# A change to a kernel

A Trainium2 kernel in raw Bass. Each change is traced through the code before it is run; then its result is given, and at the end why.

## The inputs

The reference program's inputs, by name, type and shape:

~~~text
x: float32 [128, 128, 512]
adj: bool [128, 128, 128]
L0_gnn_map_w: float32 [512, 512]
L0_gnn_map_b: float32 [512]
L0_gnn_q_w: float32 [512, 512]
L0_gnn_q_b: float32 [512]
L0_gnn_k_w: float32 [512, 512]
L0_gnn_k_b: float32 [512]
L0_gnn_gcn_map_w: float32 [512, 512]
L0_gnn_gcn_map_b: float32 [512]
L0_gnn_gcn_W: float32 [64, 64]
L1_gnn_Wq: float32 [512, 256]
L1_gnn_Wk: float32 [512, 256]
L1_gnn_Wv: float32 [512, 256]
L1_gnn_Wo: float32 [256, 512]
L1_gnn_bo: float32 [512]
~~~

## The kernel

This version passes the check below. Parts that the changes do not touch are left out, as marked.

~~~python
import math
from contextlib import ExitStack
import concourse.bass as bass
from concourse import mybir
F32 = mybir.dt.float32
U32 = mybir.dt.uint32
BF16 = mybir.dt.bfloat16
F16 = mybir.dt.float16
U8 = mybir.dt.uint8
ALU = mybir.AluOpType
ACT = mybir.ActivationFunctionType
AX_X = mybir.AxisListType.X
AX_XY = mybir.AxisListType.XY
RED = bass.bass_isa.ReduceOp
P = 128
UNROLL = 8
NAMED = 14
MAP, MAP_B, GM, QW, KW, L_FIRST = 0, 4, 5, 8, 9, 10
M, M_OUT, V, V_OUT, Q, K, LQ, LK, WO, LV, LV_OUT = range(11)
# ... lines 20 to 27 left out
BOUND_MIN = 1e-30
SQUARE_MIN = 1e-36
HALF_EXPONENT = 2.0 ** 64
EXPONENT = 0x7F800000
# ... lines 32 to 38 stand in the diff
PREP_BANKS = 4
LATE = 2
LATE_UNITS = (
    (-2, "s1a"), (-2, "s1b"), (-2, "wo"), (-2, "lv"), (-1, "lq"), (-1, "lk"), (0, "lv"), (-1, "o1e"), (0, "s1a"), (0, "s1b"),
    (-1, "o1o"), (1, "lq"), (1, "lk"), (-1, "wo"), (2, "s1a"), (2, "s1b"), (1, "o1e"), (1, "o1o"), (0, "wo"), (2, "lv"),
    (1, "wo"), (3, "o1e"), (2, "wo"), (3, "o1o"), (3, "wo"), (4, "wo"),
# ... lines 45 to 47 left out
        self.bank, self.before, self.full, self.last = bank, before, full, last
# ... lines 49 to 82 left out
def wait(engine, sem, count):
    if isinstance(count, int) and count <= 0:
        return
    engine.wait_ge(sem, count)
def settle(engine, sem, loop):
    if loop is not None:
        engine.sem_inc(sem, 1)
# ... lines 90 to 94 left out
def build(nc, x, adj, map_w, map_b, q_w, q_b, k_w, k_b, gcn_map_w, gcn_map_b, gcn_W, Wq, Wk, Wv, Wo, bo, out):
    B, S, D = x.shape
    assert S == P and B % UNROLL == 0
    H = D // gcn_W.shape[0]
    DK = D // H
    C = D // P
# ... lines 101 to 107 left out
    Slot.units = place_units(B)
    with ExitStack() as ctx:
        def sb(name, shape, dt=F32):
            return ctx.enter_context(nc.sbuf_tensor(name, shape, dt))
        def sem(name):
            return ctx.enter_context(nc.semaphore(name))
        w_m = [sb(f"w_m_{s}", [P, C, D], F16) for s in ("hi", "lo")]
        w_q = [sb(f"w_q_{s}", [P, C, D], F16) for s in ("hi", "lo")]
        w_k = [sb(f"w_k_{s}", [P, C, D], F16) for s in ("hi", "lo")]
        w_v = [sb(f"w_v_{s}", [P, C, D], F16) for s in ("hi", "lo")]
# ... lines 118 to 121 left out
        ident = sb("ident", [P, P])
        head_sel = sb("head_sel", [P, C, H], BF16)
        minus_half = sb("minus_half", [P, 2])
        plus_half = sb("plus_half", [P, 2 * H])
# ... lines 126 to 132 stand in the diff
        v_scale = sb("v_scale", [P, 2])
        v_unscale = sb("v_unscale", [P, 2])
        v_unkept = sb("v_unkept", [P, 1])
        y_scale = sb("y_scale", [P, 1])
        col_map_b = sb("col_map_b", [P, C])
        col_qb = sb("col_qb", [P, C])
        col_kb = sb("col_kb", [P, C])
        col_gb = sb("col_gb", [P, C])
# ... lines 141 to 146 left out
        bias_v = sb("bias_v", [P, D])
# ... lines 148 to 150 left out
        xa = sb("xa", [P, 2, D])
# ... lines 152 to 158 left out
        h_hl = sb("h_hl", [P, 2, 2, D], F16)
# ... lines 160 to 168 left out
        q_sb, k_sb = qk_sb[:, 0], qk_sb[:, 1]
        q_hl, k_hl = qk_hl[:, 0], qk_hl[:, 1]
# ... lines 171 to 206 left out
        rstd0 = sb("rstd0", [P, 2])
        shift0 = sb("shift0", [P, 2])
# ... lines 209 to 215 left out
        norm = sb("norm", [P, 2 * H])
# ... lines 217 to 233 left out
        k_in = sem("k_in")
# ... lines 235 to 237 left out
        cols_in = sem("cols_in")
        map_b_in = sem("map_b_in")
# ... lines 240 to 242 left out
        prep_full = sem("prep_full")
# ... lines 244 to 248 left out
        x_in = [sem(f"x_in{i}") for i in range(2)]
# ... lines 250 to 267 left out
        ln0_step = sem("ln0_step")
        h_done = sem("h_done")
# ... lines 270 to 285 left out
        h_hi = sem("h_hi")
# ... lines 287 to 293 left out
        q_hi = sem("q_hi")
# ... lines 295 to 301 left out
        largest_done = sem("largest_done")
        square_sum = sem("square_sum")
        peak_done = sem("peak_done")
        limit_step = sem("limit_step")
# ... lines 306 to 321 left out
        st_q = e_ec[:, :, :, :].rearrange("p a h n -> p (a h n)").rearrange("p (c n) -> p c n", c=C)
        st_k = h1_t[:, :, :, :, :, :].rearrange("p g a s c n -> p (g a s c n)").bitcast(F32).rearrange("p (c n) -> p c n", c=C)
        st_gcn = qk_hl[:, :, :, :, :].rearrange("p a s c n -> p (a s c n)").bitcast(F32).rearrange("p (c n) -> p c n", c=C)
        st_l = [(h1_sb[:, :, :], Wo, w_o, WO),
                (x1[:, 4:6, :].rearrange("p a (c n) -> p (a c) n", c=2), Wq, w_lq, LQ),
# ... lines 327 to 336 stand in the diff
            full = PREP.index((kind, part)) + 1
            if kind == "turn_m":
                return unit_ps[:, part], None, 0, full
            if kind in SMALL:
                return s_ps[:, 0].rearrange("p b n -> p (b n)"), prep_out[0], SMALL.index(kind), full
            place = STAGED.index(kind) * C + part
            bank = (s_ps[:, 1].rearrange("p b n -> p (b n)"), c_ps[:, 0], c_ps[:, 1])[place % 3]
            return bank, prep_out[1 + place % 3], place // 3, full
        block = ctx.enter_context(nc.Block())
        @block.sync
        def _(sp):
            def load_columns(dst, src, loaded):
                for c in range(C):
                    cols = slice(c * P, (c + 1) * P)
                    sp.dma_start(dst[:, :, cols], src[:, cols].rearrange("(c p) n -> p c n", p=P)).then_inc(loaded[c], 16)
# ... lines 352 to 368 stand in the diff
            def turn_o1(s):
                if s.has(-5):
                    sp.wait_ge(o1_lo, s.at(lambda t: t - 5 + 1))
# ... lines 372 to 387 left out
            def turn_p1(s, behind):
                if s.has(-behind):
                    sp.wait_ge(p1_lo, s.at(lambda t: t - behind + 1))
                    settle(sp, settled_sp, s.i)
                    if s.has(-behind - 2):
                        sp.wait_ge(unit_full, s.unit("o1e" if behind == 4 else "o1o", back=1).full)
# ... lines 394 to 397 left out
            def turn_e(s, part, ready):
                if s.has(0):
                    sp.wait_ge(ready, s.at(lambda t: t + 1))
                    settle(sp, settled_sp, s.i)
                    wait(sp, av_full, s.at(lambda t: t if t != B - 1 else t - 1))
# ... lines 403 to 423 left out
            def turn_x(s):
                for a in range(2):
                    if s.has(3 + a):
                        sp.wait_ge(h_lo, s.at(lambda t: t + 3 + a + 1))
                        settle(sp, settled_sp, s.i)
                        if s.has(0):
                            sp.wait_ge(unit_full, s.unit("vb", back=3).full)
                        settle(sp, settled_sp, s.i)
                        sp.dma_start_transpose(h_t[:, (s.n + 3) // 2 % 2, a].rearrange("p s c n -> p (s c) n"),
                                               h_hl[:, a].rearrange("p s n -> p (s n)")).then_inc(h_in, 16)
            def load_x(s):
                for a in range(2):
                    if s.has(5 + a):
# ... lines 437 to 439 left out
                        sp.dma_start(xa[:, a, :], x[s.graph(5 + a)]).then_inc(x_in[a], 16)
# ... lines 441 to 464 left out
            first = Slot(-3, None, B)
# ... lines 466 to 503 left out
            for i in range(2):
                sp.wait_ge(y_out[i], 16 * (B // 2))
        @block.gpsimd
        def _(pool):
            nc.gpsimd.memset(gcn_bd[:, :], 0.0).then_inc(consts, 1)
            nc.gpsimd.memset(ident[:, :], 0.0).then_inc(consts, 1)
# ... lines 510 to 567 left out
            def x_lower(s):
                for a in range(2):
                    if s.has(3 + a):
                        pool.wait_ge(h_hi, s.at(lambda t: t + 3 + a + 1))
                        nc.gpsimd.tensor_tensor(h_hl[:, a, 1, :], xa[:, a, :], h_hl[:, a, 0, :],
                                                ALU.subtract).then_inc(h_lo, 1)
            def q_lower(s, half):
                if s.has(1):
                    pool.wait_ge(q_hi, s.at(lambda t: t + 1 + half + 1))
# ... lines 577 to 598 left out
            def norm_rows(s):
                if s.has(1):
                    u = s.unit("norm")
                    pool.wait_ge(unit_out[u.bank], u.before + 1)
                    nc.gpsimd.tensor_tensor(norm[:, :], sq_sum[:, :], plus_half[:, :], ALU.pow).then_inc(norm_done, 1)
                    if s.has(-1):
                        pool.wait_ge(unit_full, s.unit("nt", back=2).full)
                    pool.wait_ge(norm_done, s.at(lambda t: (t + 1) // 2 + 1))
                    parts = norm_parts[:, 0:P].rearrange("p (a k x) -> p a k x", a=2, k=H)
                    rows = norm[:, :].rearrange("p (a x) -> p a x", a=2)
                    nc.gpsimd.tensor_copy(parts[:, :, 1:4, :], rows.unsqueeze(2).broadcast_to([P, 2, 3, 2 * C])).then_inc(norm_split, 1)
                    pool.wait_ge(norm_split, s.at(lambda t: 2 * ((t + 1) // 2) + 1))
                    nc.gpsimd.tensor_tensor(parts[:, :, 0:5:4, :], rows.unsqueeze(2).broadcast_to([P, 2, 2, 2 * C]),
                                            parts[:, :, 1, :].unsqueeze(2).broadcast_to([P, 2, 2, 2 * C]),
                                            ALU.subtract).then_inc(norm_split, 1)
# ... lines 614 to 630 left out
            def norm_l0(s):
                if s.has(4):
                    before = s.at(lambda t: 4 * ((t + 4) // 2))
                    pool.wait_ge(mv0_done, s.at(lambda t: t + 4 + 2))
                    wait(pool, h_done, s.at(lambda t: t + 4))
                    settle(pool, settled_pool, s.i)
                    nc.gpsimd.tensor_scalar(ve0[:, :], mv0[:, :, 1], LN_EPS, 1.0 / (H_SCALE * H_SCALE), ALU.add, ALU.mult).then_inc(ln0_step, 1)
                    nc.gpsimd.tensor_scalar(nm0[:, :], mv0[:, :, 0], -1.0, None, ALU.mult).then_inc(ln0_step, 1)
                    pool.wait_ge(ln0_step, before + 2)
                    nc.gpsimd.tensor_tensor(rstd0[:, :], ve0[:, :], minus_half[:, 0:2], ALU.pow).then_inc(ln0_step, 1)
                    pool.wait_ge(ln0_step, before + 3)
                    nc.gpsimd.tensor_tensor(shift0[:, :], nm0[:, :], rstd0[:, :], ALU.mult).then_inc(ln0_step, 1)
            def slot(s):
# ... lines 644 to 656 left out
                else:
# ... lines 658 to 666 left out
                    norm_l0(s)
            norm_l0(Slot(-4, None, B))
            x_lower(Slot(-3, None, B))
            pool.wait_ge(consts, 7)
# ... lines 671 to 685 stand in the diff
            h1_lower(a)
            v_lower(a)
            norm_l1(a)
# ... lines 689 to 715 left out
        def _(act):
# ... lines 717 to 724 left out
            def scores_exp(s):
                if s.has(0):
                    wait(act, den_done, s.at(lambda t: t - 1))
                    act.wait_ge(mx_done, s.at(lambda t: t + 1))
                    nc.scalar.activation(neg_mx[:, :], mx[:, :], ACT.Copy, bias=LOG_EXP_SCALE, scale=-SCALE).then_inc(neg_mx_done, 1)
                    act.wait_ge(neg_mx_done, s.at(lambda t: t + 1))
                    exp_rows(e_of(s), neg_mx[:, :], H, e_done, row_sum[:, s.n % 2, :])
            def l1_exp(s, behind):
                if s.has(-behind):
                    b = (s.n - behind) % 2
                    act.wait_ge(lmx_done, s.at(lambda t: t - behind + 1))
                    nc.scalar.activation(neg_lmx[:, b, :], lmx[:, b, :], ACT.Copy, bias=LOG_EXP_SCALE, scale=-SCALE).then_inc(neg_lmx_done, 1)
# ... lines 737 to 740 left out
                    nc.scalar.activation(p1_hl[:, b, 0], p1_sb[:, b], ACT.Copy).then_inc(p1_hi, 1)
            def e_upper(s):
                if s.has(0):
# ... lines 744 to 746 left out
                    nc.scalar.activation(e_hl_of(s)[:, 0], e_of(s)[:, :, :], ACT.Copy).then_inc(e_hi, 1)
            def v_upper(s, name, ahead):
                if s.has(ahead):
                    u = s.unit(name)
                    act.wait_ge(unit_out[u.bank], u.before + 1)
                    wait(act, av_full, s.at(lambda t: t + ahead - 3))
                    nc.scalar.activation(v_sb[:, 0, (s.n + ahead) % 4, :, 0:DK],
                                         v_rows_sb[:, s.n % 2 + ahead - 2, :].rearrange("p (h d) -> p h d", h=H),
                                         ACT.Copy).then_inc(v_hi, 1)
            def lv_upper(s):
                if s.has(-4):
                    u = s.unit("lv")
                    act.wait_ge(unit_full, u.full)
                    if s.has(-7):
                        act.wait_ge(unit_full, s.unit("o1o", back=3).full)
                    r = (s.n - 4) % 4
                    nc.scalar.activation(lv_sb[:, 0, r:r + 2, :, 0:DH],
                                         unit_ps[:, u.bank, :].rearrange("p (a h d) -> p a h d", a=2, h=H1),
                                         ACT.Copy, scale=v_scale[:, 1:2]).then_inc(lv_hi, 1)
            def h1_rows(s):
                if s.has(-1):
# ... lines 768 to 770 left out
                    nc.scalar.activation(h1_sb[:, a, :], x1[:, (s.n - 1) % 8, :], ACT.Relu, bias=shift1[:, 0:1],
                                         scale=rstd1[:, 0:1]).then_inc(h1_done, 1)
            def h1_upper(s):
                if s.has(-1):
# ... lines 775 to 777 left out
                    nc.scalar.activation(h1_hl[:, a, 0, :], h1_sb[:, a, :], ACT.Copy).then_inc(h1_hi, 1)
            def x_rows(s):
                if s.has(3):
                    act.wait_ge(ln0_step, s.at(lambda t: 4 * ((t + 3) // 2 + 1)))
                    for a in range(2):
                        act.wait_ge(x_in[a], s.at(lambda t: 16 * ((t + 3) // 2 + 1)))
                        nc.scalar.activation(xa[:, a, :], xa[:, a, :], ACT.Relu, bias=shift0[:, a:a + 1],
                                             scale=rstd0[:, a:a + 1]).then_inc(h_done, 1)
                    wait(act, h_in, s.at(lambda t: 16 * (t + 3)))
                    for a in range(2):
                        act.wait_ge(h_done, s.at(lambda t: t + 3 + a + 1))
                        nc.scalar.activation(h_hl[:, a, 0, :], xa[:, a, :], ACT.Copy).then_inc(h_hi, 1)
            def o1_upper(s, behind):
                if s.has(-behind):
# ... lines 792 to 794 left out
                    nc.scalar.activation(o_hl[:, 0, :], o1_sb[:, :], ACT.Copy).then_inc(o1_hi, 1)
            def qk_upper(s, name, src, dst, half, done):
                if s.has(1):
                    u = s.unit(f"{name}{2 * half}{2 * half + 1}")
                    act.wait_ge(unit_out[u.bank], u.before + 1)
                    wait(act, s_full, s.at(lambda t: t + 1))
                    c = slice(2 * half, 2 * half + 2)
                    nc.scalar.activation(dst[:, 0, c, :], src[:, c, :], ACT.Copy).then_inc(done, 1)
            def squares(s):
                if s.has(2):
                    u = s.unit("m23")
                    act.wait_ge(unit_out[u.bank], u.before + 1)
                    if s.has(0):
                        act.wait_ge(unit_full, s.unit("norm", back=1).full)
                    nc.scalar.activation(sq_t[:, :, :], m_sb[:, :, :], ACT.Square).then_inc(squared, 1)
            def m_upper(s):
                if s.has(2):
                    b = (s.n + 2) // 2 % 2
                    u = s.unit("m23")
                    act.wait_ge(unit_out[u.bank], u.before + 1)
                    wait(act, c_full, s.at(lambda t: t))
                    nc.scalar.activation(m_hl[:, b, 0], m_sb[:, :, :], ACT.Copy).then_inc(m_hi, 1)
            def lqk_upper(s, name, dst, k):
                if s.has(-3):
# ... lines 819 to 822 left out
                    nc.scalar.activation(dst[:, 0].rearrange("p c n -> p (c n)"), unit_ps[:, u.bank, :], ACT.Copy,
                                         scale=unscale[:, k:k + 1]).then_inc(lqk_hi, 1)
            def slot(s):
                if s.odd:
                    x_rows(s)
                    scores_exp(s)
                    o1_upper(s, 5)
                    qk_upper(s, "q", q_sb, q_hl, 0, q_hi)
                    qk_upper(s, "q", q_sb, q_hl, 1, q_hi)
                    e_upper(s)
                    o1_upper(s, 4)
                    qk_upper(s, "k", k_sb, k_hl, 0, k_hi)
                    lqk_upper(s, "lq", lq_hl, LQ)
                    qk_upper(s, "k", k_sb, k_hl, 1, k_hi)
                    lqk_upper(s, "lk", lk_hl, LK)
                    h1_rows(s)
                    h1_upper(s)
                else:
# ... lines 841 to 851 stand in the diff
                    h1_upper(s)
                    v_upper(s, "vb", 3)
            def split_upper(kind, dst, c, k, scaled):
                ps, _, _, full = prep_at(kind, c)
                act.wait_ge(scale_done, scaled)
                act.wait_ge(prep_full, full)
                nc.scalar.activation(dst[0][:, c, :], ps, ACT.Copy, scale=scale[:, k:k + 1]).then_inc(prep_hi, 1)
            def squares_of(src, n, junk):
                nc.scalar.activation(junk, src, ACT.Square, accum_out=largest[:, n:n + 1]).then_inc(square_sum, 1)
            def l1_weights_upper():
                act.wait_ge(scale_done, 5)
# ... lines 863 to 896 stand in the diff
            over_slots(act, B, slot)
            a, b, c, d, e, f, g = late_slots(B)
            scores_exp(a)
# ... lines 900 to 907 left out
            lqk_upper(b, "lq", lq_hl, LQ)
# ... lines 909 to 928 left out
        def _(dve):
            def scores_mask(s):
                if s.has(0):
                    dve.wait_ge(a_in[s.n % 4], s.at(lambda t: 16 * (t // 4 + 1)))
                    dve.wait_ge(s_full, s.at(lambda t: t + 1))
                    wait(dve, e_lo, s.at(lambda t: t if t != B - 1 else t - 1))
# ... lines 935 to 998 left out
            def v_features(s, name, a):
                if s.has(2 + a):
# ... lines 1001 to 1003 left out
                    nc.vector.scalar_tensor_tensor(out=v_rows_sb[:, a, :], in0=unit_ps[:, u.bank, :], scalar=v_scale[:, 0:1],
                                                   in1=bias_v[:, :], op0=ALU.mult, op1=ALU.add).then_inc(unit_out[u.bank], 1)
# ... lines 1006 to 1023 left out
            def x_stats(s):
                if s.has(4):
                    for a in range(2):
                        dve.wait_ge(x_in[a], s.at(lambda t: 16 * ((t + 4) // 2 + 1)))
                        nc.vector.bn_stats(stats0[:, a, :], xa[:, a, :]).then_inc(stats0_done, 1)
                    wait(dve, ln0_step, s.at(lambda t: 4 * ((t + 4) // 2)))
                    dve.wait_ge(stats0_done, s.at(lambda t: t + 4 + 2))
                    settle(dve, settled_dve, s.i)
                    for a in range(2):
                        nc.vector.bn_aggr(mv0[:, a, :], stats0[:, a, :]).then_inc(mv0_done, 1)
            def o1_rows(s, behind):
                if s.has(-behind):
# ... lines 1036 to 1041 left out
                    nc.vector.tensor_tensor(
                        o1_sb[:, :].rearrange("p (h d) -> p h d", h=H1), o1[:, :, 0:DH],
                        inv_lsum[:, :].unsqueeze(2).broadcast_to([P, H1, DH]), ALU.mult).then_inc(unit_out[u.bank], 1)
# ... lines 1045 to 1104 left out
                                                   in1=ybuf[:, s.n % 2, :], op0=ALU.mult,
                                                   op1=ALU.add).then_inc(unit_out[u.bank], 1)
            def slot(s):
                scores_mask(s)
# ... lines 1109 to 1142 stand in the diff
                    m_features(s, 1)
                    attended(s)
                    result(s)
                    x1_stats(s)
                    v_features(s, "va", 0)
                    x_stats(s)
                    lv_lower(s)
                    square_rest(s)
                    v_features(s, "vb", 1)
            def largest_of(n, src, axis):
                nc.vector.tensor_reduce(largest[:, n:n + 1], src, axis, ALU.max,
                                        apply_absolute_value=True).then_inc(largest_done, 1)
            def peaks(kind, n, k):
                ps, _, _, full = prep_at(kind, 0)
                dve.wait_ge(prep_full, full)
                nc.vector.tensor_reduce(peak[0:n, k:k + 1], ps[0:n, 0:P], AX_X, ALU.max).then_inc(peak_done, 1)
            def tops(kind):
                ps, out, _, full = prep_at(kind, 1)
                dve.wait_ge(prep_full, full)
                return ps[:, P:2 * P], out
            def scales(cols, step):
                dve.wait_ge(limit_step, step)
                nc.vector.reciprocal(scale[:, cols], limit[:, cols]).then_inc(limit_step, 1)
                dve.wait_ge(limit_step, step + 1)
                nc.vector.tensor_scalar(scale[:, cols], scale[:, cols], TOP, None, ALU.mult).then_inc(limit_step, 1)
# ... lines 1168 to 1177 left out
            def root_powers(cols, given, step):
                nc.vector.tensor_scalar(limit[:, cols], given, SQUARE_MIN, None, ALU.max).then_inc(limit_step, 1)
                dve.wait_ge(limit_step, step + 1)
                nc.vector.tensor_scalar(limit[:, cols].bitcast(U32), limit[:, cols].bitcast(U32), 1, EXPONENT,
                                        ALU.logical_shift_right, ALU.bitwise_and).then_inc(limit_step, 1)
                dve.wait_ge(limit_step, step + 2)
                nc.vector.tensor_scalar(limit[:, cols], limit[:, cols], HALF_EXPONENT, None, ALU.mult).then_inc(limit_step, 1)
            def scale_m():
                top, out = tops("top_m")
                nc.vector.tensor_reduce(limit[:, M:M + 1], top[:, 0:C], AX_X, ALU.max).then_inc(limit_step, 1)
                dve.wait_ge(limit_step, 1)
                nc.vector.scalar_tensor_tensor(out=limit[:, M_OUT:M_OUT + 1], in0=limit[:, M:M + 1], scalar=float(D),
                                               in1=top[:, C:C + 1], op0=ALU.mult, op1=ALU.add).then_inc(limit_step, 1)
                powers(slice(M, M_OUT + 1), 2)
                dve.sem_inc(scale_done, 1)
                dve.sem_inc(out, 1)
            def scale_m_out():
                nc.vector.tensor_scalar(m_up[:, :], scale[:, M_OUT:M_OUT + 1], 0.5, None, ALU.mult).then_inc(limit_step, 1)
                nc.vector.tensor_scalar(m_down[:, :], limit[:, M_OUT:M_OUT + 1], 2.0 / TOP, None, ALU.mult).then_inc(limit_step, 1)
                dve.wait_ge(limit_step, 8)
                nc.vector.tensor_tensor(m_factor[:, :], unscale[:, M:M + 1], m_up[:, :], ALU.mult).then_inc(limit_step, 1)
                nc.vector.tensor_scalar(bias_m[:, :], col_map_b[:, :], m_up[:, 0:1], None, ALU.mult).then_inc(limit_step, 1)
                nc.vector.tensor_scalar(least_norm[:, :], m_up[:, :], m_up[:, 0:1], COS_EPS * COS_EPS, ALU.mult,
# ... lines 1201 to 1207 stand in the diff
                                        ALU.mult).then_inc(limit_step, 1)
                nc.vector.tensor_scalar(limit[:, V_OUT:V_OUT + 1], v_top[:, 2:3], v_top[:, 1:2], float(DK), ALU.mult,
                                        ALU.mult).then_inc(limit_step, 1)
                dve.wait_ge(limit_step, 15)
                nc.vector.scalar_tensor_tensor(out=limit[:, V_OUT:V_OUT + 1], in0=limit[:, V:V + 1], scalar=float(D),
                                               in1=limit[:, V_OUT:V_OUT + 1], op0=ALU.mult,
                                               op1=ALU.add).then_inc(limit_step, 1)
                powers(slice(V, V_OUT + 1), 16)
                nc.vector.tensor_tensor(v_scale[:, 0:1], scale[:, V_OUT:V_OUT + 1], unscale[:, V:V + 1],
                                        ALU.mult).then_inc(limit_step, 1)
                nc.vector.tensor_scalar(v_unscale[:, 0:1], limit[:, V_OUT:V_OUT + 1], 1.0 / TOP, None,
                                        ALU.mult).then_inc(limit_step, 1)
                nc.vector.tensor_scalar(v_unkept[:, :], limit[:, V_OUT:V_OUT + 1], -1.0 / TOP, None,
                                        ALU.mult).then_inc(limit_step, 1)
# ... lines 1222 to 1229 stand in the diff
                dve.sem_inc(scale_done, 1)
            def scale_k():
                top, out = tops("top_k")
                root_powers(slice(K, K + 1), top[:, 0:1], 31)
                scales(slice(K, K + 1), 34)
                dve.sem_inc(out, 1)
                nc.vector.tensor_scalar(qk_factor[:, 1:2], limit[:, K:K + 1], m_down[:, 0:1], 1.0 / TOP, ALU.mult,
                                        ALU.mult).then_inc(limit_step, 1)
                dve.wait_ge(limit_step, 38)
                dve.sem_inc(scale_done, 1)
            def tops_l():
                top, out = tops("top_l")
                nc.vector.tensor_copy(l_top[:, :], top[:, 0:4]).then_inc(limit_step, 1)
                dve.wait_ge(limit_step, 39)
                dve.sem_inc(out, 1)
            def scale_l():
                root_powers(slice(LQ, LV + 1), l_top[:, :], 39)
# ... lines 1247 to 1258 left out
                dve.sem_inc(scale_done, 1)
            def split_lower(kind, dst, c, k, n):
                ps, out, _, _ = prep_at(kind, c)
                dve.wait_ge(prep_hi, n + c + 1)
                ins = nc.vector.scalar_tensor_tensor(out=dst[1][:, c, :], in0=ps, scalar=scale[:, k:k + 1],
                                                     in1=dst[0][:, c, :], op0=ALU.mult, op1=ALU.subtract)
                ins.then_inc(out or m_split, 1)
            def l1_weights_lower(n):
                src, _, lw, k = st_l[n]
                dve.wait_ge(lw_hi, n + 1)
                nc.vector.scalar_tensor_tensor(out=lw[1][:, :, :], in0=src, scalar=scale[:, k:k + 1],
                                               in1=lw[0][:, :, :], op0=ALU.mult,
                                               op1=ALU.subtract).then_inc(lw_done, 1)
            early, before_0 = Slot(-2, None, B), Slot(-1, None, B)
            x_stats(Slot(-4, None, B))
            for c in range(C):
                dve.wait_ge(map_in[c], 16)
                largest_of(MAP + c, st_map[:, :, c * P:(c + 1) * P], AX_XY)
            dve.wait_ge(map_b_in, 16)
            largest_of(MAP_B, col_map_b[:, :], AX_X)
            ps, out, _, full = prep_at("turn_gcn")
            dve.wait_ge(prep_full, full)
            nc.vector.tensor_copy(gcn_bd_t[:, :], ps[:, 0:P]).then_inc(out, 1)
# ... lines 1282 to 1322 stand in the diff
            dve.wait_ge(ones_in, ONES)
            threshold_rows(before_0)
            dve.wait_ge(ones_in, ONES)
            over_slots(dve, B, slot)
            a, b, c, d, e, f, g = late_slots(B)
# ... lines 1328 to 1372 left out
        def _(pe):
            pe.wait_ge(consts, 7)
            def start_prep(kind, c=0):
                ps, out, before, _ = prep_at(kind, c)
                if out:
                    wait(pe, out, before)
                return ps
            def turn(kind, src, c):
                ps = start_prep(kind, c)
                for i in range(C):
                    ins = nc.tensor.transpose(ps[:, i * P:(i + 1) * P], src[:, i, c * P:(c + 1) * P], ident[:, :])
                ins.then_inc(prep_full, 1)
            def evicted(kind, parts=C):
# ... lines 1386 to 1398 stand in the diff
                turn("turn_m", st_map, c)
            pe.wait_ge(gcn_in, 32)
            nc.tensor.transpose(start_prep("turn_gcn")[:, 0:P], gcn_bd[:, :], ident[:, :]).then_inc(prep_full, 1)
            def make_v(c):
                ps = start_prep("make_v", c)
# ... lines 1404 to 1407 left out
                ins.then_inc(prep_full, 1)
# ... lines 1409 to 1469 left out
            def weighted_sums(s):
                if s.has(-1):
                    pe.wait_ge(et_last if s.n == B else et_in, 32 if s.n == B else s.at(lambda t: 32 * t))
# ... lines 1473 to 1533 left out
            def v_part(s, name, a):
                if s.has(2 + a):
                    ps = start_unit(s, name)
                    rows(ps, w_v, h_t[:, (s.n + 2) // 2 % 2, a]).then_inc(unit_full, 1)
# ... lines 1538 to 1547 left out
            def slot(s):
                if s.n == 3:
                    pe.wait_ge(lw_done, len(st_l))
                scores(s)
                cosines(s)
                if s.odd:
# ... lines 1554 to 1559 left out
                    qk_part(s, "k", w_k, 0)
                    lqk_part(s, "lq", w_lq)
                    qk_part(s, "k", w_k, 1)
# ... lines 1563 to 1565 left out
                else:
                    l1_scores(s)
                    m_part(s, 0)
                    m_part(s, 1)
                    weighted_sums(s)
                    output(s)
                    v_part(s, "va", 0)
# ... lines 1573 to 1585 stand in the diff
            for c in range(C):
# ... lines 1587 to 1610 stand in the diff
            over_slots(pe, B, slot)
            a, b, c, d, e, f, g = late_slots(B)
            scores(a)
            cosines(a)
# ... lines 1615 to 1621 left out
            lqk_part(b, "lq", w_lq)
# ... lines 1623 to 1659 left out
~~~

## The check

Each version is built for the chip and then run in the instruction-level simulator with its race detector on. The run must end, and the outputs must be finite and agree with the reference within bounds. A version can fail by a data race, a semaphore race, a deadlock, NaN or inf, wrong values, a read of memory that it has not written, or a refusal by the build. The simulator fills memory that was never written with NaN and refuses most reads of bytes that still belong to an earlier tile. The race detector takes semaphore waits and drains, with what follows from them, as order. Queue order serves between TensorE's matmuls and transposes, except in the row-tile case below; on another engine it does not order a compute instruction's write after an earlier compute instruction's read, whatever the distance. It also counts as data races, when nothing orders them, two engines on one PSUM bank and 32-partition quadrant, reads included; two matmuls from different row tiles of one tiling mode into one bank and quadrant; and two Pool instructions in which different Q7 cores both read or both write the same 16 partitions, the cores being counted from each operand's start partition. A wait on an engine's compute instruction covers its earlier compute instructions. Most reads of SBUF or PSUM bytes last written under another tensor's name are refused, padding included.

## Change 1, to the kernel above

~~~diff
--- before.py
+++ after.py
@@ -32,7 +32,7 @@
 B_MAX = 1 << 20
 UNITS = (
     (("s1a", -4), ("s1b", -4), ("m01", 2), ("m23", 2), ("wo", -5), ("va", 2), ("lv", -4), ("vb", 3)),
-    (("q01", 1), ("o1e", -5), ("q23", 1), ("o1o", -4), ("norm", 1), ("k01", 1), ("lq", -3), ("k23", 1), ("nt", 1), ("unused", B_MAX),
+    (("q01", 1), ("o1e", -5), ("q23", 1), ("o1o", -4), ("norm", 1), ("unused", B_MAX), ("k01", 1), ("lq", -3), ("k23", 1), ("nt", 1),
      ("lk", -3), ("wo", -5)),
 )
 BANKS = 4
@@ -126,7 +126,7 @@
         largest = sb("largest", [P, NAMED])
         peak = sb("peak", [P, NAMED])
         limit = sb("limit", [P, SCALED])
-        v_top = sb("v_top", [P, 4])
+        v_top = sb("v_top", [P, 3])
         l_top = sb("l_top", [P, 4])
         scale = sb("scale", [P, SCALED])
         unscale = sb("unscale", [P, SCALED])
@@ -327,10 +327,10 @@
                 (x1[:, 6:8, :].rearrange("p a (c n) -> p (a c) n", c=2), Wk, w_lk, LK),
                 (p1_sb[:, :, :, :].rearrange("p b h n -> p (b h n)").rearrange("p (c n) -> p c n", c=C), Wv, w_lv, LV)]
         PREP = ([("turn_m", c) for c in range(C)] + [("turn_gcn", 0), ("top_m", 0), ("top_m", 1)]
-                + [("make_v", c) for c in range(3)] + [("top_v", 0), ("top_v", 1), ("make_v", 3), ("bias_v", 0)]
-                + [("turn_q", c) for c in range(C)] + [("top_k", 0), ("top_k", 1)] + [("turn_k", c) for c in range(C)]
+                + [("make_v", c) for c in range(3)] + [("top_v", 0), ("top_v", 1), ("top_q", 0), ("top_q", 1), ("make_v", 3), ("bias_v", 0)]
+                + [("turn_q", c) for c in range(3)] + [("top_k", 0), ("turn_q", 3), ("top_k", 1)] + [("turn_k", c) for c in range(C)]
                 + [("top_l", 0), ("top_l", 1)])
-        SMALL = ("turn_gcn", "top_m", "top_v", "bias_v", "top_k", "top_l")
+        SMALL = ("turn_gcn", "top_m", "top_v", "top_q", "bias_v", "top_k", "top_l")
         STAGED = ("make_v", "turn_q", "turn_k")
         ONES = 14
         def prep_at(kind, part=0):
@@ -352,17 +352,18 @@
             def load_column(dst, src):
                 sp.dma_start(dst[:, :], src.rearrange("(c p) -> p c", p=P), allow_slow_non_contiguous=True).then_inc(cols_in, 16)
             def load_first_weights():
-                sp.dma_start(col_map_b[:, :], map_b.rearrange("(c p) -> p c", p=P),
-                             allow_slow_non_contiguous=True).then_inc(map_b_in, 16)
+                for dst, src in ((col_map_b, map_b), (col_gb, gcn_map_b)):
+                    sp.dma_start(dst[:, :], src.rearrange("(c p) -> p c", p=P),
+                                 allow_slow_non_contiguous=True).then_inc(map_b_in, 16)
                 sp.wait_ge(consts, 1)
                 for a in range(2):
                     sp.dma_start(gcn_bd[a * DK:(a + 1) * DK, a * DK:(a + 1) * DK], gcn_W).then_inc(gcn_in, 16)
                 load_columns(st_gcn, gcn_map_w, gm_in)
                 load_columns(st_q, q_w, q_in)
             def load_other_weights():
-                for dst, src in ((col_gb, gcn_map_b), (col_qb, q_b), (col_kb, k_b)):
+                sp.dma_start(st_k, k_w.rearrange("(c p) n -> p c n", p=P)).then_inc(k_in, 16)
+                for dst, src in ((col_qb, q_b), (col_kb, k_b)):
                     load_column(dst, src)
-                sp.dma_start(st_k, k_w.rearrange("(c p) n -> p c n", p=P)).then_inc(k_in, 16)
                 for dst, src, _, _ in st_l:
                     sp.dma_start(dst, src.rearrange("(c p) n -> p c n", p=P)).then_inc(l_in, 16)
                 sp.dma_start(bias_o[:, :], bo.rearrange("(a n) -> a n", a=1).broadcast_to([P, D])).then_inc(bo_in, 16)
@@ -671,15 +672,15 @@
             nc.gpsimd.tensor_copy(ident16[:, :], ident[:, :]).then_inc(ones_in, 1)
             threshold_constants()
             early, before_0 = Slot(-2, None, B), Slot(-1, None, B)
+            norm_l0(early)
             m_lower(early)
             squares_last(before_0)
-            norm_l0(early)
             x_lower(before_0)
             pool.wait_ge(scale_done, 2)
             keep_and_block(before_0)
             q_lower(before_0, 0)
+            norm_rows(before_0)
             q_lower(before_0, 1)
-            norm_rows(before_0)
             pool.wait_ge(bo_in, 16)
             over_slots(pool, B, slot)
             a, b, c, d, e, f, g = late_slots(B)
@@ -841,11 +842,11 @@
                     scores_exp(s)
                     l1_exp(s, 4)
                     e_upper(s)
-                    if s.n == 0:
-                        l1_weights_upper()
                     m_upper(s)
                     l1_exp(s, 3)
                     squares(s)
+                    if s.n == 0:
+                        l1_weights_upper()
                     v_upper(s, "va", 2)
                     lv_upper(s)
                     h1_rows(s)
@@ -863,34 +864,41 @@
                 for src, _, lw, k in st_l:
                     nc.scalar.activation(lw[0][:, :, :], src, ACT.Copy, scale=scale[:, k:k + 1]).then_inc(lw_hi, 1)
             early, before_0 = Slot(-2, None, B), Slot(-1, None, B)
-            x_rows(Slot(-3, None, B))
+            act.wait_ge(ln0_step, 4)
+            for a in range(2):
+                act.wait_ge(x_in[a], 16)
+                nc.scalar.activation(xa[:, a, :], xa[:, a, :], ACT.Relu, bias=shift0[:, a:a + 1],
+                                     scale=rstd0[:, a:a + 1]).then_inc(h_done, 1)
+                act.wait_ge(h_done, a + 1)
+                nc.scalar.activation(h_hl[:, a, 0, :], xa[:, a, :], ACT.Copy).then_inc(h_hi, 1)
+            for c in range(C):
+                split_upper("turn_m", w_m, c, M, 1)
             for c in range(C):
                 act.wait_ge(q_in[c], 16)
             squares_of(st_q, QW, w_q[0][:, :, :])
-            for c in range(C):
-                split_upper("turn_m", w_m, c, M, 1)
-            for c in range(C):
+            for c in range(3):
                 split_upper("make_v", w_v, c, V, 2)
-            m_upper(early)
-            squares(early)
             act.wait_ge(k_in, 16)
             squares_of(st_k, KW, w_k[0][:, :, :])
+            m_upper(early)
+            split_upper("make_v", w_v, 3, V, 2)
+            squares(early)
             act.wait_ge(square_sum, 1)
-            for c in range(3):
+            for c in range(C):
                 split_upper("turn_q", w_q, c, Q, 3)
             x_rows(before_0)
-            split_upper("turn_q", w_q, 3, Q, 3)
-            v_upper(early, "va", 2)
-            v_upper(early, "vb", 3)
+            act.wait_ge(square_sum, 2)
+            for c in range(3):
+                split_upper("turn_k", w_k, c, K, 4)
             qk_upper(before_0, "q", q_sb, q_hl, 0, q_hi)
-            qk_upper(before_0, "q", q_sb, q_hl, 1, q_hi)
-            act.wait_ge(square_sum, 2)
-            for c in range(C):
-                split_upper("turn_k", w_k, c, K, 4)
+            split_upper("turn_k", w_k, 3, K, 4)
             act.wait_ge(l_in, 16 * len(st_l))
             for n, (src, _, lw, _) in enumerate(st_l):
                 squares_of(src, L_FIRST + n, lw[0][:, :, :])
             act.wait_ge(square_sum, 2 + len(st_l))
+            qk_upper(before_0, "q", q_sb, q_hl, 1, q_hi)
+            v_upper(early, "va", 2)
+            v_upper(early, "vb", 3)
             qk_upper(before_0, "k", k_sb, k_hl, 0, k_hi)
             qk_upper(before_0, "k", k_sb, k_hl, 1, k_hi)
             act.wait_ge(ones_in, ONES)
@@ -1109,34 +1117,34 @@
                 if s.odd:
                     q_features(s, 0)
                     o1_rows(s, 5)
-                    if s.n == 1:
-                        l1_weights_lower(0)
                     q_features(s, 1)
                     gate(s)
-                    if s.n == 1:
-                        l1_weights_lower(1)
                     o1_rows(s, 4)
                     norm_sums(s)
                     attended(s)
                     k_features(s, 0)
+                    if s.n == 1:
+                        l1_weights_lower(0)
                     x1_stats(s)
                     k_lower(s, 0)
                     lqk_lower(s, "lq", lq_hl, LQ, 0)
                     if s.n == 1:
-                        l1_weights_lower(2)
+                        l1_weights_lower(1)
                     k_features(s, 1)
                     k_lower(s, 1)
                     threshold_rows(s)
                     lqk_lower(s, "lk", lk_hl, LK, 1)
-                    if s.n == 1:
-                        l1_weights_lower(3)
                     result(s)
                 else:
                     if s.n == 0:
                         scale_l()
+                    if s.n == 2:
+                        l1_weights_lower(2)
                     l1_mask(s, 4)
                     l1_max(s, 4)
                     m_features(s, 0)
+                    if s.n == 2:
+                        l1_weights_lower(3)
                     l1_mask(s, 3)
                     gate(s)
                     l1_max(s, 3)
@@ -1201,7 +1209,7 @@
                                         ALU.mult).then_inc(limit_step, 1)
             def scale_v():
                 top, out = tops("top_v")
-                nc.vector.tensor_copy(v_top[:, :], top[:, 0:4]).then_inc(limit_step, 1)
+                nc.vector.tensor_copy(v_top[:, :], top[:, 0:3]).then_inc(limit_step, 1)
                 dve.wait_ge(limit_step, 13)
                 dve.sem_inc(out, 1)
                 nc.vector.tensor_scalar(limit[:, V:V + 1], v_top[:, 0:1], v_top[:, 1:2], float(DK), ALU.mult,
@@ -1222,8 +1230,10 @@
                 dve.wait_ge(limit_step, 24)
                 dve.sem_inc(scale_done, 1)
             def scale_q():
-                root_powers(slice(Q, Q + 1), v_top[:, 3:4], 24)
+                top, out = tops("top_q")
+                root_powers(slice(Q, Q + 1), top[:, 0:1], 24)
                 scales(slice(Q, Q + 1), 27)
+                dve.sem_inc(out, 1)
                 nc.vector.tensor_scalar(qk_factor[:, 0:1], limit[:, Q:Q + 1], m_down[:, 0:1], 1.0 / TOP, ALU.mult,
                                         ALU.mult).then_inc(limit_step, 1)
                 dve.wait_ge(limit_step, 31)
@@ -1282,41 +1292,46 @@
             peaks("top_m", C + 1, 0)
             scale_m()
             for c in range(C):
-                split_lower("turn_m", w_m, c, M, 0)
-            scale_m_out()
-            for c in range(C):
                 dve.wait_ge(gm_in[c], 16)
-            dve.wait_ge(cols_in, 48)
             largest_of(GM, st_gcn, AX_XY)
             largest_of(GM + 1, gcn_bd[:, :], AX_X)
             largest_of(GM + 2, col_gb[:, :], AX_X)
-            peaks("top_v", 4, 1)
+            for c in range(C):
+                split_lower("turn_m", w_m, c, M, 0)
+                if c == 1:
+                    peaks("top_v", 3, 1)
+            scale_m_out()
             scale_v()
+            peaks("top_q", 1, 2)
+            for c in range(3):
+                split_lower("make_v", w_v, c, V, C)
             m_features(early, 0)
+            scale_q()
+            x_stats(early)
             m_features(early, 1)
-            for c in range(C):
-                split_lower("make_v", w_v, c, V, C)
-            scale_q()
+            split_lower("make_v", w_v, 3, V, C)
             square_rest(early)
-            x_stats(early)
             ps, out, _, full = prep_at("bias_v")
             dve.wait_ge(prep_full, full)
             nc.vector.tensor_scalar(bias_v[:, :], ps, scale[:, V_OUT:V_OUT + 1], None, ALU.mult).then_inc(out, 1)
             dve.wait_ge(out, prep_at("bias_v")[2] + 1)
-            for c in range(C):
+            dve.wait_ge(cols_in, 32)
+            peaks("top_k", 1, 3)
+            for c in range(3):
                 split_lower("turn_q", w_q, c, Q, 2 * C)
             v_features(early, "va", 0)
+            split_lower("turn_q", w_q, 3, Q, 2 * C)
+            scale_k()
             v_features(early, "vb", 1)
-            peaks("top_k", 1, 2)
-            scale_k()
+            for c in range(3):
+                split_lower("turn_k", w_k, c, K, 3 * C)
             q_features(before_0, 0)
+            split_lower("turn_k", w_k, 3, K, 3 * C)
             q_features(before_0, 1)
-            for c in range(C):
-                split_lower("turn_k", w_k, c, K, 3 * C)
             norm_sums(before_0)
             k_features(before_0, 0)
+            peaks("top_l", 4, 4)
             k_lower(before_0, 0)
-            peaks("top_l", 4, 3)
             tops_l()
             k_features(before_0, 1)
             k_lower(before_0, 1)
@@ -1386,13 +1401,11 @@
                 for c in range(parts):
                     _, out, before, _ = prep_at(kind, c)
                     pe.wait_ge(out, before + 1)
-            def top_of(kind, first, n, k, ready, count):
-                ps = start_prep(kind, 0)
-                for sem_of, value in zip(ready, count):
-                    pe.wait_ge(sem_of, value)
-                nc.tensor.transpose(ps[0:n, 0:P], largest[:, first:first + n], ident[:, :]).then_inc(prep_full, 1)
+            def gather_top(kind, first, n):
+                nc.tensor.transpose(start_prep(kind, 0)[0:n, 0:P], largest[:, first:first + n], ident[:, :]).then_inc(prep_full, 1)
+            def spread_top(kind, n, k):
                 pe.wait_ge(peak_done, k + 1)
-                nc.tensor.matmul(ps[:, P:P + n], peak[0:n, k:k + 1].broadcast_to([n, P]), ident[0:n, 0:n],
+                nc.tensor.matmul(prep_at(kind, 1)[0][:, P:P + n], peak[0:n, k:k + 1].broadcast_to([n, P]), ident[0:n, 0:n],
                                  start=True, stop=True).then_inc(prep_full, 1)
             for c in range(C):
                 pe.wait_ge(map_in[c], 16)
@@ -1573,13 +1586,20 @@
                     l1_values(s)
                     v_part(s, "vb", 1)
             early, before_0 = Slot(-2, None, B), Slot(-1, None, B)
-            top_of("top_m", MAP, C + 1, 0, (largest_done,), (C + 1,))
+            pe.wait_ge(largest_done, C + 1)
+            gather_top("top_m", MAP, C + 1)
+            spread_top("top_m", C + 1, 0)
             pe.wait_ge(prep_out[0], 1)
             for c in range(3):
                 make_v(c)
+            pe.wait_ge(largest_done, C + 4)
+            gather_top("top_v", GM, 3)
+            spread_top("top_v", 3, 1)
+            pe.wait_ge(square_sum, 1)
+            gather_top("top_q", QW, 1)
             pe.wait_ge(m_split, C)
             m_part(early, 0)
-            top_of("top_v", GM, 4, 1, (largest_done, square_sum), (C + 4, 1))
+            spread_top("top_q", 1, 2)
             m_part(early, 1)
             make_v(3)
             ps = start_prep("bias_v")
@@ -1587,24 +1607,28 @@
                 ins = nc.tensor.matmul(ps[:, c * P:(c + 1) * P], col_gb[:, c:c + 1].broadcast_to([P, P]), gcn_bd_t[:, :],
                                        start=True, stop=True)
             ins.then_inc(prep_full, 1)
+            for c in range(3):
+                turn("turn_q", st_q, c)
             evicted("make_v")
             v_part(early, "va", 0)
+            pe.wait_ge(square_sum, 2)
+            gather_top("top_k", KW, 1)
+            turn("turn_q", st_q, 3)
+            v_part(early, "vb", 1)
+            spread_top("top_k", 1, 3)
             for c in range(3):
-                turn("turn_q", st_q, c)
-            v_part(early, "vb", 1)
-            turn("turn_q", st_q, 3)
-            top_of("top_k", KW, 1, 2, (square_sum,), (2,))
+                turn("turn_k", st_k, c)
             evicted("turn_q")
             qk_part(before_0, "q", w_q, 0)
-            for c in range(3):
-                turn("turn_k", st_k, c)
+            turn("turn_k", st_k, 3)
             qk_part(before_0, "q", w_q, 1)
-            turn("turn_k", st_k, 3)
             norms(before_0)
             evicted("turn_k")
             qk_part(before_0, "k", w_k, 0)
-            top_of("top_l", L_FIRST, 4, 3, (square_sum,), (6,))
+            pe.wait_ge(square_sum, 2 + len(st_l))
+            gather_top("top_l", L_FIRST, 4)
             qk_part(before_0, "k", w_k, 1)
+            spread_top("top_l", 4, 4)
             pe.wait_ge(ones_in, ONES)
             turn_norms(before_0)
             pe.wait_ge(prep_out[0], len(SMALL))
~~~

### Trace

1. The diff, in order.
- UNITS: the "unused" entry moves earlier in the second bank plan.
- v_top goes from [P,4] to [P,3].
- PREP and SMALL gain "top_q"; "top_k" part 0 goes before "turn_q" part 3.
- SP: col_gb moves from cols_in to map_b_in, and the st_k load goes first among the other weights.
- Pool prologue: norm_l0(early) and norm_rows move up.
- ACT: l1_weights_upper moves after squares; the prologue is reordered and x_rows(-3) is written out inline.
- DVE slots: the l1_weights_lower calls move to later places.
- scale_v copies 3 columns; scale_q takes its own top.
- DVE prologue is reordered; cols_in 48 becomes cols_in 32, later.
- PE: top_of is split into gather_top and spread_top; the prologue is reordered.

2. UNITS. Bank placement comes from place_units, whose lines are left out. In the list an idle unit moves ahead of k01, lq, k23 and nt, and the printed lines show no fault in it.

3. PREP against PE issue order. Numbers: turn_m 1-4, turn_gcn 5, top_m 6,7, make_v 0-2 8-10, top_v 11,12, top_q 13,14, make_v 3 15, bias_v 16, turn_q 0-2 17-19, top_k part 0 20, turn_q 3 21, top_k part 1 22, turn_k 23-26, top_l 27,28. PE issues gather and spread of top_v, gather top_q, m_part 0, spread top_q, m_part 1, make_v(3), bias_v, turn_q 0-2, gather top_k, turn_q 3, spread top_k, turn_k, then top_l. Every `.then_inc(prep_full, 1)` falls on its number.

4. Is the small bank released in the same order? The SMALL indices run from turn_gcn 0 and top_m 1 through top_v 2, top_q 3, bias_v 4 and top_k 5 to top_l 6. DVE increments prep_out[0] in gcn copy, scale_m, scale_v, scale_q, bias_v, scale_k, tops_l, giving 1 to 7. In scale_q the only read of `top` is root_powers' first instruction, and `dve.wait_ge(limit_step, step + 1)` covers it before `dve.sem_inc(out, 1)`. The final PE wait is len(SMALL) = 7, which matches.

5. Peaks. Columns k = 0..4 and peak_done values 1..5 follow DVE order m, v, q, k, l. spread_top waits k+1, so each transposed read is finished before the matmul writes the same bank. The one-row top_q has the same shape as the earlier one-row top_k.

6. limit_step. scale_v still makes one copy, ending at 24. scale_q has root_powers 25-27, then scales from 27, and the final wait of 31 keeps the old count. v_top's readers use columns 0 to 2 only, so shrinking it loses nothing.

7. Could PE, ACT and DVE lock? DVE's peaks("top_v") sits after turn_m part 1; PE reaches it through make_v 0-2, whose banks have `before` 0, and largest_done 8, which DVE gives earlier. Gather top_q needs square_sum 1, and ACT does that square after turn_m. ACT's make_v 3 follows m_upper(early), which needs m_features 1; DVE runs that before its make_v 3 lower. turn_q 3 (place 7, bank 1, before 2) needs make_v 1 and turn_q 0 lowered; DVE waits only for number 20 before turn_q 0. turn_k place 9 needs three evictions of bank 0, ending with turn_q 2, also earlier. No cycle appears in the printed lines.

8. col_gb. SP now runs
`for dst, src in ((col_map_b, map_b), (col_gb, gcn_map_b)):` with `.then_inc(map_b_in, 16)` on each, with no wait between the two. The total is 32. The DVE prologue keeps, unchanged and outside every hunk, `dve.wait_ge(map_b_in, 16)` before `largest_of(MAP_B, col_map_b[:, :], AX_X)`. Can 16 be reached without col_map_b landed? The Trainium skill's page on DMA bandwidth and descriptors says a DMA's 16 come from engines finishing separately, or partly from the sequencer at once, and that two DMAs in flight on one semaphore can fill each other's count; it also says completion is not FIFO per issuing engine. So increments of either DMA can meet this wait.

9. Who waits for col_gb before `largest_of(GM + 2, col_gb[:, :], AX_X)`? The removed `dve.wait_ge(cols_in, 48)` used to. In its place stand only the gm_in[c] waits, for other DMAs issued later on the queue. The new `dve.wait_ge(cols_in, 32)` counts col_qb and col_kb and comes much later. No printed wait reaches map_b_in 32. The read of col_gb therefore rests on the gm_in[c] waits, with no wait that counts its own DMA in full. PE's bias_v matmul reads col_gb with largest_done behind it, so it inherits DVE's waits.

10. Remaining places. cols_in 32 equals two loads. Inline x_rows: ln0_step 4, x_in 16, h_done a+1 match x_rows for the first pair. Moved l1 lowers: Wv in p1_sb is lowered in slot 2, and l1_exp on graph 0 starts at slot 3 or 4; PE waits lw_done at slot 3. For h1_sb the waits of h1_rows are left out, so that place stays undecided.

11. Ranking. The ambiguous wait on map_b_in at 16 with 32 in flight is met first, in the DVE prologue, on every schedule. The read of col_gb comes later in the same stream. The expected result is a semaphore race, with a data race as the nearest alternative.

Verdict before the run: it fails with a semaphore race (chance of passing: 5 in 100).

### Result

The version failed with a semaphore race.

~~~text
SemaphoreRace: DVE (I-15636) waits for semaphore $116 map_b_in >= 16, which can be met by SP (I-58) (incremented it to 16) and also by SP (I-59) (incremented it to 32): on hardware the wait may pass after either.
~~~

## Trying a fix

Steps 8 and 9 found this: I-58 and I-59 are the col_map_b and col_gb loads, and I-15636 is the DVE wait for 16. One wait for 32 before MAP_B must count both; its place also covers GM + 2 and, through largest_done, PE's bias_v.

~~~diff
--- before.py
+++ after.py
@@ -1285,5 +1285,5 @@
                 dve.wait_ge(map_in[c], 16)
                 largest_of(MAP + c, st_map[:, :, c * P:(c + 1) * P], AX_XY)
-            dve.wait_ge(map_b_in, 16)
+            dve.wait_ge(map_b_in, 32)
             largest_of(MAP_B, col_map_b[:, :], AX_X)
             ps, out, _, full = prep_at("turn_gcn")
~~~

Both DMAs add 16 and nothing further increments map_b_in in the printed lines, so 32 means that both columns have landed. SP issues them before its wait for consts, so the larger count adds no printed cycle. The reordered prologue's counts and banks recount cleanly. The remaining risk is a hidden second fault in left-out lines, such as another wait on map_b_in or cols_in, or a staging buffer reused too early; that weighs moderately. Chance of passing: 84 in 100.

The patched version passed the check.

The run confirms the larger count: the patched version passed, though it was not run on a chip. The patch cures the fault, since 32 needs both loads complete, and it also puts the read of `col_gb` behind them. It gives up one overlap: the reduction of `col_map_b` now waits for `col_gb` too, which a separate semaphore would avoid. The early load stays, and no other printed wait needs mending.

## Why change 1 failed

The check's rule decides the case: a wait that different, unordered increments can meet is a semaphore race. Before the change, `map_b_in` had one load and one count of 16, while `dve.wait_ge(cols_in, 48)` covered `col_gb`. A chip is exposed as well, by the page that step 8 names; this kernel was not run on one.

The trace in hindsight. The forecast was right, and step 8 decided it. The read of `col_gb` in step 9 was not reported; in the patched version the wait of 32 comes earlier on DVE.

Step 10 is false in "starts at slot 3 or 4": ACT's `slot` calls `l1_exp` only in the even branch, with 4 and 3 behind, so graph 0 comes at slot 4. The conclusion drawn there stands.

Recounted and sound: prep numbers 1 to 28, prep_out[0] of 7, largest_done of 8. Step 2 rests on the left-out place_units, step 6's total of 31 partly on left-out lines, and step 10 leaves h1_sb open. The failing result settles none of these; the patched version's pass shows no fault there in the simulator.

To carry over. When a DMA load moves to another semaphore, recount every wait on both. A load that a wait does not count is safe if its increment is ordered after that wait or after the increments that the wait counts. Otherwise raise the wait to count it, order it so, or give it a semaphore of its own. Then find which wait now stands before each reader of the moved buffer.
